# A change to a kernel

A Trainium2 kernel in Tile for eight cores. Each change is traced through the code before it is run; then its result is given, and at the end why.

## The inputs

From the reference program:

~~~python
kernel_name = 'mk_seq_postln_d1_jaxref_r8_39df27'
_drawn_inputs = setup_float32
def setup_float32(seed: int=0):
    np.random.seed(seed)
    _w = jnp.asarray
    def _L0_attn_setup():
        import jax, jax.numpy as jnp
        import numpy as np
        D_MODEL = 128
        NUM_HEADS = 16
        D_K = D_MODEL // NUM_HEADS
        ROPE_THETA = 10000.0
        def _apply_rope(t):
            S, dk = (t.shape[-2], t.shape[-1])
            inv_freq = 1.0 / ROPE_THETA ** (jnp.arange(0, dk, 2) / dk)
            angles = jnp.outer(jnp.arange(S), inv_freq)
            cos = jnp.repeat(jnp.cos(angles), 2, axis=-1).astype(t.dtype)
            sin = jnp.repeat(jnp.sin(angles), 2, axis=-1).astype(t.dtype)
            t_even = t[..., 0::2]
            t_odd = t[..., 1::2]
            t_rot = jnp.stack([-t_odd, t_even], axis=-1).reshape(t.shape)
            return t * cos + t_rot * sin
        key = jax.random.key(0)
        kx, kq, kk, kv, ko = jax.random.split(key, 5)
        B, S = (4, 256)
        std = (2.0 / (D_MODEL + D_MODEL)) ** 0.5
        def w(k):
            return jax.random.truncated_normal(k, -3.0, 3.0, (D_MODEL, D_MODEL), jnp.float32) * std
        return {'x': jax.random.normal(kx, (B, S, D_MODEL), jnp.float32), 'Wq': w(kq), 'Wk': w(kk), 'Wv': w(kv), 'Wo': w(ko)}
    _L0_attn_in = _L0_attn_setup()
    def _L0_ffn_setup():
        import jax, jax.numpy as jnp
        import numpy as np
        B, S, H, E, F = (2, 256, 128, 8, 512)
        key = jax.random.key(0)
        k1, k2, k3, k4 = jax.random.split(key, 4)
        h = jax.random.normal(k1, (B, S, H), dtype=jnp.float32)
        Wr = jax.random.normal(k2, (H, E), dtype=jnp.float32) / np.sqrt(H)
        W1 = jax.random.normal(k3, (E, H, F), dtype=jnp.float32) / np.sqrt(H)
        W2 = jax.random.normal(k4, (E, F, H), dtype=jnp.float32) / np.sqrt(F)
        return {'h': h, 'Wr': Wr, 'W1': W1, 'W2': W2}
    _L0_ffn_in = _L0_ffn_setup()
    _d = {'L0_attn_x': _L0_attn_in['x'], 'L0_attn_Wq': _L0_attn_in['Wq'], 'L0_attn_Wk': _L0_attn_in['Wk'], 'L0_attn_Wv': _L0_attn_in['Wv'], 'L0_attn_Wo': _L0_attn_in['Wo'], 'L0_ffn_Wr': _L0_ffn_in['Wr'], 'L0_ffn_W1': _L0_ffn_in['W1'], 'L0_ffn_W2': _L0_ffn_in['W2']}
    _x0 = _d['L0_attn_x']
    _d['L0_attn_x'] = jax.random.normal(jax.random.fold_in(jax.random.key(0), 1), (4, 1024, 128), dtype=_x0.dtype)
    del _x0
    return _d
def setup_float32(seed=0):
    import zlib
    import numpy as np
    out = dict(_drawn_inputs(seed))
    spreads = {}
    factors = {}
    for name, (base, spread) in spreads.items():
        noise = np.random.default_rng([zlib.crc32(name.encode()), seed]).standard_normal(out[name].shape)
        drawn = base * np.exp(spread * noise) if base else spread * noise
        out[name] = jnp.asarray(drawn.astype(out[name].dtype))
    for name, factor in factors.items():
        out[name] = (out[name] * factor).astype(out[name].dtype)
    return out
def setup_inputs():
    return {k: jnp.asarray(v).astype(jnp.bfloat16) for k, v in setup_float32(0).items()}
~~~

## The kernel

This version passes the check below. Lines that stand in the diff are not repeated here, as marked.

~~~python
import numpy as np
import ml_dtypes
# ... lines 3 to 50 stand in the diff
        tc.sbuf_pool(name="pp", bufs=4) as ppool,
        tc.psum_pool(name="psS", bufs=2) as psS,
        tc.psum_pool(name="psO", bufs=1) as psO,
        tc.psum_pool(name="psH", bufs=2) as psH,
        tc.psum_pool(name="psY", bufs=1) as psY,
# ... lines 56 to 306 stand in the diff
        ) as cc:
            for t in range(4):
                cc.remote_dma_broadcast_einops(
                    every[t][:], ot[t][:], remote_sem=cc.sems[t], repeat="R p f -> S p R f"
                )
# ... lines 312 to 317 stand in the diff
~~~

## The check

Each version is built for the chip and then run in the instruction-level simulator with its race detector on. The run must end, and the outputs must be finite and agree with the reference within bounds. A version can fail by a data race, a semaphore race, a deadlock, NaN or inf, wrong values, a read of memory that it has not written, or a refusal by the build. The simulator fills memory that was never written with NaN and refuses most reads of bytes that still belong to an earlier tile. Tile gives a tile its slot at its first write; tiles of one tag take their slots in the order in which the code first writes them, while other ready work may be reordered; a deadlock over slots is found when the kernel is built.

## Change 1, to the kernel above

~~~diff
--- before.py
+++ after.py
@@ -3,48 +3,50 @@
 from concourse import bass, mybir
 F32 = mybir.dt.float32
 BF = mybir.dt.bfloat16
-U32 = mybir.dt.uint32
+I32 = mybir.dt.int32
 A = mybir.AluOpType
 ACT = mybir.ActivationFunctionType
 X = mybir.AxisListType.X
+ET = mybir.EngineType
 S, D, H, DK, E, F = 1024, 128, 16, 8, 8, 512
 EPS = 1e-5
+SC = float(1.0 / np.sqrt(DK))
+BOUND = 60.0
+BOUND_BITS = int(np.float32(BOUND / SC).view(np.int32))
+NEG = -1e30
 def input_shard_spec():
     return {"L0_attn_x": (("core_a", "core_b"), None, None)}
 def _tables():
+    b = ml_dtypes.bfloat16
     inv = 1.0 / 10000.0 ** (np.arange(0, DK, 2) / DK)
     ang = np.outer(np.arange(S), inv)
-    cos = np.repeat(np.cos(ang), 2, axis=-1)
-    sin = np.repeat(np.sin(ang), 2, axis=-1)
-    cosT = np.tile(cos.T, (H, 1))
-    sinT = np.tile(sin.T, (H, 1))
-    tk = np.stack([cosT, sinT], axis=1)
+    cosT = np.tile(np.repeat(np.cos(ang), 2, axis=-1).T, (H, 1))
+    sinT = np.tile(np.repeat(np.sin(ang), 2, axis=-1).T, (H, 1))
+    rope = np.stack([np.stack([m.reshape(128, 4, 256)[:, t] for m in (cosT, sinT)], 1) for t in range(4)], 0)
     k = np.arange(128)[:, None]
     i = np.arange(64)[None, :]
-    own = np.zeros((2, 128, 2 * 512 + 64))
-    for c in range(2):
-        own[c, :, 0:512] = cosT[:, c::2]
-        own[c, :, 512:1024] = sinT[:, c::2]
-        own[c, :, 1024:1088] = np.where(2 * i + c >= k, 0.0, -1e5)
-    ident = np.eye(128)
-    hm = np.zeros((128, H, 128))
+    negm = np.stack([np.where(2 * i + c >= k, 0.0, NEG) for c in range(2)], 1)
+    q = np.arange(128)[:, None]
+    kk = np.arange(256)[None, :]
+    negq = np.stack([np.where(2 * q + c >= kk, 0.0, NEG) for c in range(2)], 1)
+    hm = np.zeros((128, H))
+    hm2 = np.zeros((128, H))
     for h in range(H):
-        hm[8 * h : 8 * h + 8, h, :] = 1.0
-    b = ml_dtypes.bfloat16
-    return tk.astype(b), own.astype(b), ident.astype(b), hm.astype(b)
+        hm[8 * h : 8 * h + 8, h] = 1.0
+        hm2[64 + h if h < 8 else h - 8, h] = 1.0
+    small = np.concatenate([np.eye(128), hm, negm.reshape(128, 128)], 1)
+    smallf = np.concatenate([np.eye(128), hm2], 1).astype(np.float32)
+    return rope.astype(b), small.astype(b), negq.astype(b), smallf
 def kernel(tc, ins, outs):
     nc = tc.nc
     x = ins["L0_attn_x"][0]
-    tk, own, ident, hm = _tables()
-    d_tk = nc.inline_tensor(tk, name="rope_k")
-    d_own = nc.inline_tensor(own, name="own_tabs")
-    d_id = nc.inline_tensor(ident, name="ident")
-    d_hm = nc.inline_tensor(hm, name="headmask")
-    d_idf = nc.inline_tensor(np.eye(128).astype(np.float32), name="identf")
-    pidp = nc.gpsimd.partition_id()
-    cpool = pidp % 2
-    pide = nc.tensor.partition_id()
-    cpe = pide % 2
+    rope, small, negq, smallf = _tables()
+    d_rope = nc.inline_tensor(rope, name="rope_tab")
+    d_small = nc.inline_tensor(small, name="small_tab")
+    d_negq = nc.inline_tensor(negq, name="negq_tab")
+    d_smallf = nc.inline_tensor(smallf, name="smallf_tab")
+    cpool = nc.gpsimd.partition_id() % 2
+    cpe = nc.tensor.partition_id() % 2
     with (
         tc.sbuf_pool(name="const", bufs=1) as cp,
         tc.sbuf_pool(name="work", bufs=2) as wp,
@@ -56,251 +58,418 @@
     ):
         x_sb = [cp.tile([128, 2, 128], BF, name=f"x_sb{t}") for t in range(4)]
         xv = x.rearrange("(t p c) d -> t p c d", t=4, c=2)
-        idb = cp.tile([128, 128], BF, name="idb")
+        smt = cp.tile([128, 272], BF, name="smt")
+        smf = cp.tile([128, 144], F32, name="smf")
         wq = cp.tile([128, 128], BF, name="wq")
         wk = cp.tile([128, 128], BF, name="wk")
         wv = cp.tile([128, 128], BF, name="wv")
         wo = cp.tile([128, 128], BF, name="wo")
         wr = cp.tile([128, E], BF, name="wr")
         wrf = cp.tile([128, E], F32, name="wrf")
-        idf = cp.tile([128, 128], F32, name="idf")
-        tkt = cp.tile([128, 2, 1024], BF, name="tkt")
-        ownt = cp.tile([128, 1088], BF, name="ownt")
-        hmt = cp.tile([128, H, 128], BF, name="hmt")
-        xo = cp.tile([128, 4, 128], BF, name="xo")
+        tab = [cp.tile([128, 2, 384], BF, name=f"tab{t}") for t in range(4)]
+        ngq = cp.tile([128, 2, 256], BF, name="ngq")
         w1 = cp.tile([128, E, 512], BF, name="w1")
         w2 = cp.tile([128, E, 4, 128], BF, name="w2")
+        idb = smt[:, 0:128]
+        hms = smt[:, 128:144]
+        idf = smf[:, 0:128]
+        hm2 = smf[:, 128:144]
         nc.sync.dma_start(out=x_sb[0][:], in_=xv[0])
         nc.scalar.dma_start(out=wk[:], in_=ins["L0_attn_Wk"][:, :])
-        nc.sync.dma_start(out=idb[:], in_=d_id[:, :])
+        nc.sync.dma_start(out=smt[:], in_=d_small[:, :])
         nc.scalar.dma_start(out=wq[:], in_=ins["L0_attn_Wq"][:, :])
-        nc.sync.dma_start(out=tkt[:], in_=d_tk[:, :, :])
-        nc.gpsimd.dma_start(
-            out=ownt[:], in_=d_own[bass.ds(cpool, 1), :, :].rearrange("o p f -> p (o f)")
-        )
+        nc.sync.dma_start(out=tab[0][:, :, 0:256], in_=d_rope[0])
         nc.sync.dma_start(out=x_sb[1][:], in_=xv[1])
+        nc.scalar.dma_start(out=wv[:], in_=ins["L0_attn_Wv"][:, :])
+        nc.sync.dma_start(out=tab[1][:, :, 0:256], in_=d_rope[1])
         nc.sync.dma_start(out=x_sb[2][:], in_=xv[2])
+        nc.sync.dma_start(out=tab[2][:, :, 0:256], in_=d_rope[2])
         nc.sync.dma_start(out=x_sb[3][:], in_=xv[3])
-        nc.scalar.dma_start(out=wv[:], in_=ins["L0_attn_Wv"][:, :])
-        nc.scalar.dma_start(out=hmt[:], in_=d_hm[:, :, :])
-        nc.gpsimd.dma_start(
-            out=xo[:],
-            in_=x.rearrange("(t p c) d -> p t c d", t=4, c=2)[:, :, bass.ds(cpool, 1), :].rearrange(
-                "p t o d -> p t (o d)"
-            ),
-        )
+        nc.sync.dma_start(out=tab[3][:, :, 0:256], in_=d_rope[3])
+        nc.sync.dma_start(out=ngq[:], in_=d_negq[:, :, :])
+        nc.sync.dma_start(out=smf[:], in_=d_smallf[:, :])
         nc.sync.dma_start(out=wo[:], in_=ins["L0_attn_Wo"][:, :])
         nc.sync.dma_start(out=wr[:], in_=ins["L0_ffn_Wr"][:, :])
-        nc.sync.dma_start(out=idf[:], in_=d_idf[:, :])
         nc.sync.dma_start(out=w1[:], in_=ins["L0_ffn_W1"].rearrange("e h f -> h e f"))
-        nc.sync.dma_start(out=w2[:], in_=ins["L0_ffn_W2"].rearrange("e (a p) h -> p e a h", p=128))
+        nc.sync.dma_start(out=w2[:], in_=ins["L0_ffn_W2"].rearrange("e (p a) h -> p e a h", a=4))
         kA = cp.tile([128, 1024], BF, name="kA")
         kB = cp.tile([128, 1024], BF, name="kB")
-        nc.gpsimd.memset(kA[64:128, :], 1.0)
-        nc.gpsimd.memset(kB[0:64, :], 1.0)
         vaug = cp.tile([128, 8, H, 9], BF, name="vaug")
-        nc.gpsimd.memset(vaug[:, :, :, 8:9], 1.0)
         pz = [cp.tile([128, H, 128], BF, name=f"pz{i}") for i in range(2)]
-        for i in range(2):
-            nc.gpsimd.memset(pz[i][:, :, 0:64], 0.0)
         wqr = cp.tile([128, 128], BF, name="wqr")
         wkr = cp.tile([128, 128], BF, name="wkr")
-        eps_t = cp.tile([128, 1], F32, name="eps_t")
         nhalf = cp.tile([128, 1], F32, name="nhalf")
-        nc.vector.memset(nhalf[:], -0.5)
-        for w, wrot in ((wk, wkr), (wq, wqr)):
-            a = w[:].rearrange("p (i two) -> p i two", two=2)
-            b = wrot[:].rearrange("p (i two) -> p i two", two=2)
-            nc.scalar.activation(b[:, :, 0:1], a[:, :, 1:2], ACT.Copy, scale=-1.0)
-            nc.scalar.activation(b[:, :, 1:2], a[:, :, 0:1], ACT.Copy)
-        nc.vector.tensor_copy(wrf[:], wr[:])
-        idbp = idb
+        e1 = cp.tile([128, 1], F32, name="e1")
+        negm = cp.tile([128, 64], BF, name="negm")
+        hmt = cp.tile([128, H, 128], BF, name="hmt")
+        dum = cp.tile([128, 512], BF, name="dum")
         xT = [cp.tile([128, 256], BF, name=f"xT{t}") for t in range(4)]
         qm = [cp.tile([128, H, 128], BF, name=f"qm{t}") for t in range(4)]
-        def setup(t):
+        am = [cp.tile([128, 3], F32, name=f"am{t}") for t in range(4)]
+        mk = [cp.tile([128, 1], F32, name=f"mk{t}") for t in range(4)]
+        flag = [cp.tile([1, 1], F32, name=f"flag{t}") for t in range(4)]
+        ot = [cp.tile([128, 128], BF, name=f"ot{t}") for t in range(4)]
+        every = [cp.tile([128, 8, 128], BF, name=f"every{t}") for t in range(4)]
+        def kq_step(t):
             pst = psH.tile([128, 2, 128], BF, name="pst", tag="h")
             for c in range(2):
-                nc.tensor.transpose(pst[:, c, :], x_sb[t][:, c, :], idbp[:])
-            nc.scalar.activation(xT[t][:].rearrange("d (n c) -> d c n", c=2), pst[:], ACT.Copy)
-            xn = xT[t][:]
-            psk = psS.tile([128, 1024], F32, name="psk", tag="s")
-            nc.tensor.matmul(psk[:, 0:256], wk[:], xn, start=True, stop=True)
-            nc.tensor.matmul(psk[:, 512:768], wkr[:], xn, start=True, stop=True)
-            t1 = wp.tile([128, 256], BF, name="t1")
-            t2 = wp.tile([128, 256], BF, name="t2")
+                nc.tensor.transpose(pst[:, c, :], x_sb[t][:, c, :], idb)
+            ev = nc.scalar.activation if t == 0 else None
+            if t == 0:
+                nc.scalar.activation(xT[t][:].rearrange("d (n c) -> d c n", c=2), pst[:], ACT.Copy)
+            else:
+                nc.vector.tensor_copy(xT[t][:].rearrange("d (n c) -> d c n", c=2), pst[:])
+        kqt = [None] * 4
+        def proj_step(t):
+            xq = xT[t][:, bass.ds(cpe, 128, step=2)]
+            p1 = psH.tile([128, 512], F32, name="p1", tag="h")
+            nc.tensor.matmul(p1[:, 0:256], wk[:], xT[t][:], start=True, stop=True)
+            nc.tensor.matmul(p1[:, 256:384], wq[:], xq, start=True, stop=True)
+            p2 = psH.tile([128, 512], F32, name="p2", tag="h")
+            nc.tensor.matmul(p2[:, 0:256], wkr[:], xT[t][:], start=True, stop=True)
+            nc.tensor.matmul(p2[:, 256:384], wqr[:], xq, start=True, stop=True)
+            t1 = wp.tile([128, 384], BF, name="t1")
+            t2 = wp.tile([128, 384], BF, name="t2")
+            nc.vector.tensor_tensor(t1[:], p1[:, 0:384], tab[t][:, 0, :], A.mult)
+            nc.vector.tensor_tensor(t2[:], p2[:, 0:384], tab[t][:, 1, :], A.mult)
+            kq = wp.tile([128, 384], BF, name="kq")
+            nc.vector.tensor_tensor(kq[:], t1[:], t2[:], A.add)
+            kqt[t] = kq
+        def amax_step(t):
+            kq = kqt[t]
+            nc.vector.tensor_reduce(
+                am[t][:], kq[:].rearrange("p (a n) -> p a n", a=3), X, A.max, apply_absolute_value=True
+            )
+            bq = wp.tile([128, 1], BF, name="bq")
+            if t == 0:
+                nc.vector.tensor_tensor(mk[t][:], am[t][:, 0:1], am[t][:, 1:2], A.max)
+            else:
+                nc.vector.scalar_tensor_tensor(
+                    mk[t][:], am[t][:, 0:1], am[t][:, 1:2], mk[t - 1][:], A.max, A.max
+                )
+            nc.vector.tensor_tensor(bq[:], mk[t][:], am[t][:, 2:3], A.mult)
+            pf = psY.tile([128, H], F32, name="pf", tag="y")
+            nc.tensor.matmul(pf[:], bq[:].broadcast_to([128, 128]), hms, start=True, stop=True)
+            return pf
+        def flag_step(t, pf):
+            nc.vector.tensor_reduce(flag[t][:], pf[0:1, :], X, A.max)
+        def copy_step(t):
+            kq = kqt[t]
             sl = slice(256 * t, 256 * t + 256)
-            nc.vector.tensor_tensor(t1[:], psk[:, 0:256], tkt[:, 0, sl], A.mult)
-            nc.vector.tensor_tensor(t2[:], psk[:, 512:768], tkt[:, 1, sl], A.mult)
-            nc.vector.tensor_tensor(kA[0:64, sl], t1[0:64, :], t2[0:64, :], A.add)
-            nc.vector.tensor_tensor(kB[64:128, sl], t1[64:128, :], t2[64:128, :], A.add)
-            psq = psS.tile([128, 1024], F32, name="psq", tag="s")
-            xq = xT[t][:, bass.ds(cpe, 128, step=2)]
-            nc.tensor.matmul(psq[:, 0:128], wq[:], xq, start=True, stop=True)
-            nc.tensor.matmul(psq[:, 512:640], wqr[:], xq, start=True, stop=True)
-            q1 = wp.tile([128, 128], BF, name="q1")
-            q2 = wp.tile([128, 128], BF, name="q2")
-            q3 = wp.tile([128, 128], BF, name="q3")
-            nc.vector.tensor_tensor(q1[:], psq[:, 0:128], ownt[:, 128 * t : 128 * t + 128], A.mult)
-            nc.vector.tensor_tensor(
-                q2[:], psq[:, 512:640], ownt[:, 512 + 128 * t : 640 + 128 * t], A.mult
+            if t == 0:
+                nc.scalar.activation(kA[0:64, sl], kq[0:64, 0:256], ACT.Copy)
+                nc.scalar.activation(kB[64:128, sl], kq[64:128, 0:256], ACT.Copy)
+            else:
+                nc.gpsimd.tensor_copy(kA[0:64, sl], kq[0:64, 0:256])
+                nc.gpsimd.tensor_copy(kB[64:128, sl], kq[64:128, 0:256])
+        def mask_step(t, half):
+            hs = slice(8 * half, 8 * half + 8)
+            eng = nc.vector if t <= 1 else nc.gpsimd
+            eng.tensor_tensor(
+                qm[t][:, hs, :], hmt[:, hs, :],
+                kqt[t][:, 256:384].unsqueeze(1).broadcast_to([128, 8, 128]), A.mult,
             )
-            nc.vector.tensor_tensor(q3[:], q1[:], q2[:], A.add)
-            eng = nc.vector if t == 0 else nc.gpsimd
-            eng.tensor_tensor(
-                qm[t][:], hmt[:], q3[:].unsqueeze(1).broadcast_to([128, H, 128]), A.mult
-            )
+        def v_step(t):
             psv = psH.tile([128, 2, H, 8], F32, name="psv", tag="h")
             for j in range(2):
                 nc.tensor.matmul(
                     psv[:, j, :, :].rearrange("p h d -> p (h d)"),
-                    xT[t][:, 128 * j : 128 * j + 128],
-                    wv[:],
-                    start=True,
-                    stop=True,
-                )
-            nc.vector.tensor_copy(vaug[:, 2 * t : 2 * t + 2, :, 0:8], psv[:])
-        negm = ownt[:, 1024:1088]
-        SC = float(1.0 / np.sqrt(DK))
-        def attn(t):
-            po = psO.tile([128, H, 9], F32, name="po", tag="o")
-            first = True
+                    xT[t][:, 128 * j : 128 * j + 128], wv[:], start=True, stop=True,
+                )
+            if t == 0:
+                nc.scalar.activation(vaug[:, 0:2, :, 0:8], psv[:], ACT.Copy)
+            else:
+                nc.vector.tensor_copy(vaug[:, 2 * t : 2 * t + 2, :, 0:8], psv[:])
+        def guard(t):
+            r = nc.values_load(
+                flag[t][0:1, 0:1].bitcast(I32), engines=[ET.PE, ET.DVE],
+                skip_runtime_bounds_check_because="any bit pattern is a valid outcome",
+            )
+            n = 256 * (t + 1)
+            with tc.If(r > BOUND_BITS, preferred_fallthrough_block=False):
+                mc = wp.tile([128, 128], F32, name="mc")
+                nc.vector.memset(mc[:], 0.0)
+                for h in range(H):
+                    kt = kA if h < 8 else kB
+                    ps = psS.tile([128, 1024], F32, name="ps", tag="s")
+                    for b0 in range(0, n, 512):
+                        nn = min(512, n - b0)
+                        last = b0 + nn == n
+                        nc.tensor.matmul(
+                            ps[:, b0 : b0 + nn], qm[t][:, h, :], kt[:, b0 : b0 + nn],
+                            start=True, stop=not last,
+                        )
+                        if last:
+                            nc.tensor.matmul(
+                                ps[:, n - 256 : n], idb, ngq[:, bass.ds(cpe, 1), :], start=False, stop=True
+                            )
+                    col = 64 + h if h < 8 else h - 8
+                    nc.vector.tensor_reduce(mc[:, col : col + 1], ps[:, 0:n], X, A.max)
+                mcb = wp.tile([128, 128], BF, name="mcb")
+                nc.vector.tensor_scalar(mcb[:], mc[:], -1.0, None, A.mult)
+                pm = psH.tile([128, 128], BF, name="pm", tag="h")
+                nc.tensor.transpose(pm[:], mcb[:], idb)
+                for h in range(H):
+                    nc.vector.scalar_tensor_tensor(
+                        qm[t][:, h, :], pm[:], hm2[:, h : h + 1], qm[t][:, h, :], A.mult, A.add
+                    )
+        chunks = []
+        for t in range(4):
             for kb in range(2 * t + 1):
                 for half in range(2):
-                    kt = kA if half == 0 else kB
-                    ps = psS.tile([128, 1024], F32, name="ps", tag="s")
-                    for g in range(2):
-                        h0 = 8 * half + 4 * g
-                        diag = kb == 2 * t
-                        o = ps[:, 512 * g : 512 * g + 512]
+                    chunks.append((t, kb, half))
+            chunks.append((t, 2 * t + 1, 2))
+        po = [None] * 4
+        pstile = {}
+        ptile = {}
+        def scores(ci):
+            t, kb, half = chunks[ci]
+            ps = psS.tile([128, 1024], F32, name="ps", tag="s")
+            ksl = slice(128 * kb, 128 * kb + 128)
+            if half < 2:
+                kt = kA if half == 0 else kB
+                diag = kb == 2 * t
+                for g in range(2):
+                    h0 = 8 * half + 4 * g
+                    o = ps[:, 512 * g : 512 * g + 512]
+                    nc.tensor.matmul(o, kt[:, ksl], qm[t][:, h0 : h0 + 4, :], start=True, stop=not diag)
+                    if diag:
                         nc.tensor.matmul(
-                            o, kt[:, 128 * kb : 128 * kb + 128], qm[t][:, h0 : h0 + 4, :],
-                            start=True, stop=not diag,
+                            o.rearrange("p (h n) -> p h n", h=4)[:, :, 0:64], idb,
+                            negm[:].unsqueeze(1).broadcast_to([128, 4, 64]), start=False, stop=True,
                         )
-                        if diag:
-                            nc.tensor.matmul(
-                                o.rearrange("p (h n) -> p h n", h=4)[:, :, 0:64],
-                                idb[:],
-                                negm.unsqueeze(1).broadcast_to([128, 4, 64]),
-                                start=False, stop=True,
-                            )
-                    p = ppool.tile([128, 8, 128], BF, name="p")
-                    nc.scalar.activation(p[:].rearrange("p h n -> p (h n)"), ps[:], ACT.Exp, scale=SC)
-                    for j in range(8):
-                        h = 8 * half + j
-                        nc.tensor.matmul(
-                            po[:, h, :], p[:, j, :], vaug[:, kb, h, :],
-                            start=first, stop=False, skip_group_check=True,
-                        )
-                        first = False
-            kb = 2 * t + 1
-            ps = psS.tile([128, 1024], F32, name="ps", tag="s")
-            for half in range(2):
-                kt = kA if half == 0 else kB
-                o = ps[:, 512 * half : 512 * half + 512]
+            else:
+                for g in range(2):
+                    kt = kA if g == 0 else kB
+                    o = ps[:, 512 * g : 512 * g + 512]
+                    nc.tensor.matmul(
+                        o, kt[:, ksl], qm[t][:, 8 * g : 8 * g + 8, 64:128], start=True, stop=False
+                    )
+                    nc.tensor.matmul(
+                        o.rearrange("p (h n) -> p h n", h=8), idb,
+                        negm[:].unsqueeze(1).broadcast_to([128, 8, 64]), start=False, stop=True,
+                    )
+            pstile[ci] = ps
+        def expo(ci):
+            t, kb, half = chunks[ci]
+            ps = pstile.pop(ci)
+            if half < 2:
+                p = ppool.tile([128, 8, 128], BF, name="p")
+                nc.scalar.activation(p[:].rearrange("p h n -> p (h n)"), ps[:], ACT.Exp, scale=SC)
+            else:
+                p = pz[t % 2]
+                nc.scalar.activation(
+                    p[:, :, 64:128], ps[:].rearrange("p (h n) -> p h n", h=16), ACT.Exp, scale=SC
+                )
+            ptile[ci] = p
+        def pv(ci):
+            t, kb, half = chunks[ci]
+            if kb == 0 and half == 0:
+                po[t] = psO.tile([128, H, 9], F32, name="po", tag="o")
+            p = ptile.pop(ci)
+            hh = range(8 * half, 8 * half + 8) if half < 2 else range(H)
+            for j, h in enumerate(hh):
                 nc.tensor.matmul(
-                    o, kt[:, 128 * kb : 128 * kb + 128], qm[t][:, 8 * half : 8 * half + 8, 64:128],
-                    start=True, stop=False,
-                )
-                nc.tensor.matmul(
-                    o.rearrange("p (h n) -> p h n", h=8), idb[:],
-                    negm.unsqueeze(1).broadcast_to([128, 8, 64]), start=False, stop=True,
-                )
-            p = pz[t % 2]
-            nc.scalar.activation(
-                p[:, :, 64:128], ps[:].rearrange("p (h n) -> p h n", h=16), ACT.Exp, scale=SC
-            )
-            for h in range(H):
-                nc.tensor.matmul(
-                    po[:, h, :], p[:, h, :], vaug[:, kb, h, :],
-                    start=False, stop=True, skip_group_check=True,
-                )
-            return po
-        def layernorm(src, dst_list, nm):
+                    po[t][:, h, :], p[:, j, :], vaug[:, kb, h, :],
+                    start=(kb == 0 and h == 0), stop=(half == 2), skip_group_check=True,
+                )
+        def ln_stats(src):
             st = wp.tile([128, 6], F32, name="st")
             nc.vector.bn_stats(st[:], src)
             mv = wp.tile([128, 2], F32, name="mv")
             nc.vector.bn_aggr(mv[:], st[:])
             ve = wp.tile([128, 1], F32, name="ve")
-            nc.gpsimd.tensor_scalar(ve[:], mv[:, 1:2], EPS, 1.0, A.add, A.mult)
+            nc.vector.tensor_scalar(ve[:], mv[:, 1:2], EPS, None, A.add)
             rs = wp.tile([128, 1], F32, name="rs")
             nc.gpsimd.tensor_tensor(rs[:], ve[:], nhalf[:], A.pow)
-            for dst in dst_list:
-                nc.vector.tensor_scalar(dst, src, mv[:, 0:1], rs[:], A.subtract, A.mult)
-        ot = [cp.tile([128, 128], BF, name=f"ot{t}") for t in range(4)]
-        def post(t, po):
-            rc = wp.tile([128, H, 1], F32, name="rc")
-            nc.vector.reciprocal(rc[:], po[:, :, 8:9])
-            on = wp.tile([128, H, 8], BF, name="on")
-            nc.vector.tensor_tensor(on[:], po[:, :, 0:8], rc[:].broadcast_to([128, H, 8]), A.mult)
-            pt = psY.tile([128, 128], BF, name="pt", tag="y")
-            nc.tensor.transpose(pt[:], on[:].rearrange("p h d -> p (h d)"), idb[:])
-            onT = wp.tile([128, 128], BF, name="onT")
-            nc.vector.tensor_copy(onT[:], pt[:])
-            py = psY.tile([128, 128], F32, name="py", tag="y")
-            nc.tensor.matmul(py[:], onT[:], wo[:], start=True, stop=False)
-            nc.tensor.matmul(py[:], idb[:], xo[:, t, :], start=False, stop=True)
-            h1 = wp.tile([128, 128], F32, name="h1")
-            layernorm(py[:], [h1[:]], "a")
-            ph = psY.tile([128, 128], F32, name="ph", tag="y")
-            nc.tensor.transpose(ph[:], h1[:], idf[:])
-            h1Tf = wp.tile([128, 128], F32, name="h1Tf")
-            h1T = wp.tile([128, 128], BF, name="h1T")
-            nc.vector.tensor_copy(h1T[:], ph[:])
-            nc.vector.tensor_copy(h1Tf[:], ph[:])
-            pl = psY.tile([128, E], F32, name="pl", tag="y")
-            nc.tensor.matmul(pl[:], h1Tf[:], wrf[:], start=True, stop=True)
-            lg = wp.tile([128, E], F32, name="lg")
-            nc.vector.tensor_copy(lg[:], pl[:])
-            m8 = wp.tile([128, 8], F32, name="m8")
-            nc.vector.max(m8[:], lg[:])
-            G = wp.tile([128, E], F32, name="G")
-            nm = wp.tile([128, 1], F32, name="nm")
-            nc.vector.tensor_scalar(nm[:], m8[:, 0:1], -1.0, None, A.mult)
-            ex = wp.tile([128, E], F32, name="ex")
-            nc.scalar.activation(ex[:], lg[:], ACT.Exp, bias=nm[:])
-            sel = wp.tile([128, E], F32, name="sel")
-            nc.vector.scalar_tensor_tensor(sel[:], lg[:], m8[:, 1:2], ex[:], A.is_ge, A.mult)
-            ss = wp.tile([128, 1], F32, name="ss")
-            nc.vector.tensor_reduce(ss[:], sel[:], X, A.add)
-            rss = wp.tile([128, 1], F32, name="rss")
-            nc.vector.reciprocal(rss[:], ss[:])
-            nc.vector.tensor_scalar(G[:], sel[:], rss[:], None, A.mult)
-            acc = h1
-            for e0 in range(0, E, 4):
-                hids = []
-                for e in range(e0, e0 + 4):
+            return mv, rs
+        def post_steps(t):
+            st = {}
+            def s1():
+                rc = wp.tile([128, H, 1], F32, name="rc")
+                nc.vector.reciprocal(rc[:], po[t][:, :, 8:9])
+                on = wp.tile([128, H, 8], BF, name="on")
+                nc.vector.tensor_tensor(on[:], po[t][:, :, 0:8], rc[:].broadcast_to([128, H, 8]), A.mult)
+                st["on"] = on
+            def s2():
+                pt = psH.tile([128, 128], BF, name="pt", tag="h")
+                nc.tensor.transpose(pt[:], st["on"][:].rearrange("p h d -> p (h d)"), idb)
+                onT = wp.tile([128, 128], BF, name="onT")
+                nc.vector.tensor_copy(onT[:], pt[:])
+                st["onT"] = onT
+            def s3():
+                py = psH.tile([128, 128], F32, name="py", tag="h")
+                nc.tensor.matmul(py[:], st["onT"][:], wo[:], start=True, stop=False)
+                nc.tensor.matmul(py[:], idb, x_sb[t][:, bass.ds(cpe, 1), :], start=False, stop=True)
+                st["mv"], st["rs"] = ln_stats(py[:])
+                st["py"] = py
+            def s4():
+                h1 = wp.tile([128, 128], F32, name="h1")
+                nc.vector.tensor_scalar(h1[:], st["py"][:], st["mv"][:, 0:1], st["rs"][:], A.subtract, A.mult)
+                st["h1"] = h1
+            def s5():
+                ph = psH.tile([128, 128], F32, name="ph", tag="h")
+                nc.tensor.transpose(ph[:], st["h1"][:], idf)
+                h1T = wp.tile([128, 128], BF, name="h1T")
+                nc.vector.tensor_copy(h1T[:], ph[:])
+                h1Tf = wp.tile([128, 128], F32, name="h1Tf")
+                nc.vector.tensor_copy(h1Tf[:], ph[:])
+                st["h1T"], st["h1Tf"] = h1T, h1Tf
+            def s6():
+                pl = psH.tile([128, E], F32, name="pl", tag="h")
+                nc.tensor.matmul(pl[:], st["h1Tf"][:], wrf[:], start=True, stop=True)
+                lg = wp.tile([128, E], F32, name="lg")
+                nc.vector.tensor_copy(lg[:], pl[:])
+                m8 = wp.tile([128, 8], F32, name="m8")
+                nc.vector.max(m8[:], lg[:])
+                d = wp.tile([128, 1], F32, name="d")
+                nc.vector.tensor_tensor(d[:], m8[:, 1:2], m8[:, 0:1], A.subtract)
+                ex = wp.tile([128, 1], F32, name="ex")
+                nc.gpsimd.tensor_tensor(ex[:], e1[:], d[:], A.pow)
+                st.update(lg=lg, m8=m8, ex=ex)
+            def s7():
+                ex, m8, lg = st["ex"], st["m8"], st["lg"]
+                den = wp.tile([128, 1], F32, name="den")
+                nc.vector.tensor_scalar(den[:], ex[:], 1.0, None, A.add)
+                w1_ = wp.tile([128, 1], F32, name="w1_")
+                nc.vector.reciprocal(w1_[:], den[:])
+                w2_ = wp.tile([128, 1], F32, name="w2_")
+                nc.vector.tensor_tensor(w2_[:], ex[:], w1_[:], A.mult)
+                dw = wp.tile([128, 1], F32, name="dw")
+                nc.vector.tensor_tensor(dw[:], w1_[:], w2_[:], A.subtract)
+                ga = wp.tile([128, E], F32, name="ga")
+                nc.vector.tensor_scalar(ga[:], lg[:], m8[:, 1:2], w2_[:], A.is_ge, A.mult)
+                gb = wp.tile([128, E], F32, name="gb")
+                nc.vector.tensor_scalar(gb[:], lg[:], m8[:, 0:1], dw[:], A.is_ge, A.mult)
+                G = wp.tile([128, E], F32, name="G")
+                nc.vector.tensor_tensor(G[:], ga[:], gb[:], A.add)
+                st["G"] = G
+                st["acc"] = st["h1"]
+            hid = {}
+            def f1(e):
+                def go():
                     phd = psH.tile([128, 4, 128], F32, name="phd", tag="h")
+                    w1v = w1[:, e, :].rearrange("h (p a) -> h a p", a=4)
                     for f in range(4):
-                        nc.tensor.matmul(
-                            phd[:, f, :], w1[:, e, 128 * f : 128 * f + 128], h1T[:], start=True, stop=True
+                        nc.tensor.matmul(phd[:, f, :], w1v[:, f, :], st["h1T"][:], start=True, stop=True)
+                    hd = wp.tile([128, 4, 128], BF, name="hd", bufs=4)
+                    if t == 3 and e % 2 == 1:
+                        nc.scalar.activation(hd[:], phd[:], ACT.Relu)
+                    else:
+                        nc.vector.tensor_scalar(hd[:], phd[:], 0.0, None, A.max)
+                    hid[e] = hd
+                return go
+            def f2(e):
+                def go():
+                    if e % 4 == 0:
+                        st["pe"] = psY.tile([128, 4, 128], F32, name="pe", tag="y")
+                    pe = st["pe"]
+                    hd = hid.pop(e)
+                    for f in range(4):
+                        nc.tensor.matmul(pe[:, e % 4, :], hd[:, f, :], w2[:, e, f, :], start=f == 0, stop=f == 3)
+                return go
+            def f3(e4):
+                def go():
+                    for j in range(4):
+                        e = 4 * e4 + j
+                        na = wp.tile([128, 128], F32, name="na")
+                        nc.vector.scalar_tensor_tensor(
+                            na[:], st["pe"][:, j, :], st["G"][:, e : e + 1], st["acc"][:], A.mult, A.add
                         )
-                    hid = wp.tile([128, 4, 128], BF, name=f"hid{e % 4}")
-                    nc.vector.tensor_scalar(hid[:], phd[:], 0.0, None, A.max)
-                    hids.append(hid)
-                pe = psY.tile([128, 4, 128], F32, name="pe", tag="y")
-                for j in range(4):
-                    for f in range(4):
-                        nc.tensor.matmul(
-                            pe[:, j, :], hids[j][:, f, :], w2[:, e0 + j, f, :], start=f == 0, stop=f == 3
-                        )
-                for j in range(4):
-                    na = wp.tile([128, 128], F32, name="na")
-                    nc.vector.scalar_tensor_tensor(
-                        na[:], pe[:, j, :], G[:, e0 + j : e0 + j + 1], acc[:], A.mult, A.add
+                        st["acc"] = na
+                return go
+            def s8():
+                st["mv"], st["rs"] = ln_stats(st["acc"][:])
+            def s9():
+                nc.vector.tensor_scalar(ot[t][:], st["acc"][:], st["mv"][:, 0:1], st["rs"][:], A.subtract, A.mult)
+            pe_ffn = [f1(0), f1(1), f2(0), f1(2), f2(1), f1(3), f2(2), f1(4), f2(3), f3(0), f1(5), f1(6),
+                      f2(4), f2(5), f1(7), f2(6), f2(7), f3(1), s8, s9]
+            return [s1], [s2, s3, s4, s5, s6, s7] + pe_ffn
+        with tc.manual_schedule(engines={ET.PE, ET.Activation, ET.DVE, ET.Pool}):
+            nc.vector.memset(dum[:], 0.0)
+            nc.gpsimd.memset(kA[64:128, :], 1.0)
+            nc.gpsimd.memset(kB[0:64, :], 1.0)
+            pw = psS.tile([128, 1024], F32, name="pw", tag="s")
+            for _ in range(5):
+                nc.tensor.matmul(pw[:, 0:512], dum[:, 0:128], dum[:], start=True, stop=True)
+            for w, wrot in ((wk, wkr), (wq, wqr)):
+                a = w[:].rearrange("p (i two) -> p i two", two=2)
+                b = wrot[:].rearrange("p (i two) -> p i two", two=2)
+                nc.vector.tensor_scalar(b[:, :, 0:1], a[:, :, 1:2], -1.0, None, A.mult)
+                nc.vector.tensor_copy(b[:, :, 1:2], a[:, :, 0:1])
+            nc.vector.memset(nhalf[:], -0.5)
+            nc.vector.memset(e1[:], float(np.e))
+            kq_step(0)
+            nc.scalar.activation(
+                hmt[:], hms.unsqueeze(2).broadcast_to([128, H, 128]), ACT.Copy
+            )
+            for t in range(4):
+                nc.gpsimd.tensor_copy(
+                    tab[t][:, :, 256:384], tab[t][:, :, bass.ds(cpool, 128, step=2)]
+                )
+                if t == 0:
+                    nc.gpsimd.tensor_copy(
+                        negm[:],
+                        smt[:, 144:272].rearrange("p (c n) -> p c n", c=2)[:, bass.ds(cpool, 1), :].rearrange(
+                            "p o n -> p (o n)"
+                        ),
                     )
-                    acc = na
-            layernorm(acc[:], [ot[t][:]], "b")
-        setup(0)
-        pos = [None] * 4
-        pos[0] = attn(0)
-        setup(1)
-        setup(2)
-        setup(3)
-        post(0, pos[0])
-        for t in range(1, 4):
-            pos[t] = attn(t)
-            post(t, pos[t])
-        every = [cp.tile([128, 8, 128], BF, name=f"every{t}") for t in range(4)]
+                    nc.gpsimd.memset(vaug[:, :, :, 8:9], 1.0)
+                    for i in range(2):
+                        nc.gpsimd.memset(pz[i][:, :, 0:64], 0.0)
+            proj_step(0)
+            pf = amax_step(0)
+            copy_step(0)
+            v_step(0)
+            mask_step(0, 0)
+            flag_step(0, pf)
+            mask_step(0, 1)
+            nc.vector.tensor_copy(wrf[:], wr[:])
+            guard(0)
+            pend = {}
+            def setup_fill(t):
+                def am_go():
+                    pend[t] = amax_step(t)
+                return [
+                    lambda: kq_step(t), lambda: proj_step(t), lambda: (copy_step(t), am_go()),
+                    lambda: (mask_step(t, 0), v_step(t)), lambda: (flag_step(t, pend[t]), mask_step(t, 1)),
+                ]
+            fillers = []
+            NCH = len(chunks)
+            first_of = {t: min(i for i, c in enumerate(chunks) if c[0] == t) for t in range(4)}
+            last_of = {t: max(i for i, c in enumerate(chunks) if c[0] == t) for t in range(4)}
+            fillers += setup_fill(1)
+            scores(0)
+            for i in range(NCH):
+                if i + 1 < NCH:
+                    tn = chunks[i + 1][0]
+                    if i + 1 == first_of[tn]:
+                        while fillers and tn == 1:
+                            fillers.pop(0)()
+                        guard(tn)
+                    scores(i + 1)
+                expo(i)
+                if i >= 1:
+                    pv(i - 1)
+                    tp = chunks[i - 1][0]
+                    if i - 1 == last_of[tp]:
+                        a, b = post_steps(tp)
+                        a[0]()
+                        if tp == 0:
+                            fillers = b[:6] + setup_fill(2) + b[6:]
+                        elif tp == 1:
+                            fillers = setup_fill(3) + fillers + b
+                        else:
+                            fillers = fillers + b
+                nf = 2
+                for _ in range(nf):
+                    if fillers:
+                        fillers.pop(0)()
+            pv(NCH - 1)
+            a, b = post_steps(3)
+            a[0]()
+            for f in fillers + b:
+                f()
         ov = outs[0].rearrange("b (t p c) d -> t p b (c d)", t=4, c=2)
         with tc.collective(
             replica_groups=[list(range(8))], shared_outs=[e[:] for e in every], sems=4
@@ -312,6 +481,4 @@
             for t in range(4):
                 cc.wait_inc(cc.sems[t], 16, acquire=[every[t][:]])
         for t in range(4):
-            nc.sync.dma_start(
-                out=ov[t], in_=every[t][:].rearrange("p (b c) d -> p b (c d)", c=2)
-            )
+            nc.sync.dma_start(out=ov[t], in_=every[t][:].rearrange("p (b c) d -> p b (c d)", c=2))
~~~

### Trace

**Step 1. Hunks in order.**
- Header and tables: adds `I32`, `ET`, `BOUND_BITS` and `NEG`. The tables become `rope`, `small` [128,272], `negq` [128,2,256] and `smallf` [128,144].
- Constants and loads: `smt`, `smf`, `tab[t]`, `ngq`. `xo`, `ownt`, `tkt` go. The `w2` layout becomes `(p a)`.
- Setup splits into `kq_step`, `proj_step`, `amax_step`, `copy_step`, `mask_step`, `v_step`, `flag_step`. PSUM tag "h" is shared, and `pf` takes tag "y".
- `guard(t)`: a runtime `If` on PE and DVE, with tags "s" and "h" inside.
- `scores`, `expo`, `pv` work over `chunks`; `post_steps` returns closures, with `pe` on tag "y".
- A `manual_schedule` over PE, Activation, DVE and Pool drives a filler list.
- The tail reflows one store.

**Step 2. PSUM space.** `psS` bufs=2 of [128,1024] F32 is 4 KiB each, so 4 banks. `psO` bufs=1 is 16·9·4 = 576 B, padded to 1 bank. `psH` bufs=2 is 2 banks at most 2 KiB each. `psY` bufs=1, whose largest tile `pe` [128,4,128] F32 is exactly 2 KiB, is 1 bank. The sum is 8 of 8 banks. It fits, with no slack in any tag.

**Step 3. Table shapes.** `small` joins 128 + 16 + 128 = 272 columns, matching `smt`. `smallf` is 128 + 16 = 144, matching `smf`. `rope[t]` is [128,2,256], loaded into `tab[t][:, :, 0:256]`; columns 256:384 come from a Pool copy at step 2 from `cpool`, issued before `proj_step(0)` reads `tab`. With `w2` as `(p a)`, hidden unit 4p+a sits at [p, a]; `w1v` uses the same `(p a) -> a p`, so the contraction order agrees.

**Step 4. Are masked rows and pads written?** `kA[64:128]` and `kB[0:64]` are set to 1.0 by the first Pool memsets. `pz[i][:, :, 0:64]` and the ones column of `vaug` are written in the `t == 0` branch. `negm` is copied there too. `hmt` is written by ACT before `mask_step(0, 0)`. In `guard`, `mc` is zeroed before the per-head columns are filled. These reads are all supplied.

**Step 5. The chunk numbering.** t=0 gives kb=0 with two halves plus one closing chunk: 0..2. t=1 gives 3·2+1 = 7: 3..9. t=2 gives 11: 10..20. t=3 gives 15: 21..35. So `first_of` = 0, 3, 10, 21 and `last_of` = 2, 9, 20, 35.

**Step 6. First trips.** Fillers start as the five items of `setup_fill(1)`. i=0 pops `kq_step(1)` and `proj_step(1)`. i=1 pops the copy/amax item and the mask/v item. i=2 meets `i + 1 == first_of[1]`, drains the flag item, then calls `guard(1)` and `scores(3)`. Every `kqt[1]`, `qm[1]` and `flag[1]` access is ready.

**Step 7. After tile 0.** i=3 runs `pv(2)`, then `s1`, and sets `fillers = b[:6] + setup_fill(2) + b[6:]`. Pops: i=3 s2, s3; i=4 s4, s5; i=5 s6, s7; i=6 kq, proj for t=2; i=7 copy/amax, mask/v; i=8 flag item, `f1(0)`; i=9 `f1(1)`, `f2(0)`. `guard(2)` comes at i=9 before those pops, when `flag[2]` already exists. Is `po` safe with one buffer? `s1` of tile 0 is issued at i=3, and `po[1]` is first written by `pv(3)` at i=4, so the reader precedes the new tile.

**Step 8. Tag "y" through that stretch.** `pf` for t=2 is written at i=7 and read by `flag_step` at i=8. Then `f2(0)` at i=9 executes `st["pe"] = psY.tile(...)` and writes `pe[:, 0, :]`. The pf slot is released by then. After i=9 the only "y" slot belongs to tile 0's `pe`. Its remaining users are `f2(1)`, `f2(2)`, `f2(3)`, which write columns 1, 2, 3, and `f3(0)`, which reads all four.

**Step 9. The next refill.** At i=10, `pv(9)` closes t=1 and the branch runs `fillers = setup_fill(3) + fillers + b`. The old list still holds 17 items, beginning `f1(2)`, `f2(1)`. The five setup items now stand in front. i=10 pops `kq_step(3)` and `proj_step(3)`; i=11 pops the copy item, whose `am_go` calls `amax_step(3)`. That does `pf = psY.tile([128, H], F32, name="pf", tag="y")` and a PE matmul into it.

Can this matmul get a slot? `psY` has `bufs=1`, held by `pe`. Release needs `f2(1)`, `f2(2)`, `f2(3)` on PE and `f3(0)` on DVE. Those PE matmuls are written later, from i=12 on, after `flag_step(3)` and `mask_step(3, 1)`.

**Step 10. Can reordering rescue it?** The whole loop lies under `tc.manual_schedule(engines={ET.PE, ET.Activation, ET.DVE, ET.Pool})`, whose name and engine list say that these engines keep the written order. PE then stands at the `pf` matmul, waiting for `pe` to be released, while the matmuls that finish `pe` stand behind it in the same PE stream. The cycle is PE on itself, independent of data or timing. Without a fixed order `f2(1)` could move ahead, but the context is there precisely to fix it. The definition of `manual_schedule` is not printed; this reading is the one assumption.

**Step 11. Remaining places.** `f1` keeps `hd` with bufs=4, and at most two are unread at i=10. `kq` has two slots, and `kqt[1]` is finished long before `kq` of t=3. `rs` and `ex` use Pool `pow` on SBUF operands only, so no Pool operand lies in PSUM. `pf` is read by DVE. The two projections in `p1` are complete one-matmul groups in disjoint columns, so the second `start` clearing bits loses no data. The router weights use e^(m2−m1), giving a two-way softmax; finite.

**Step 12. Weighing.** The slot cycle on "y" at i=11 holds on every run and is met when the kernel is built, before any value is computed. Nothing found precedes it; an operand refusal by the builder in the `values_load` or `If` path remains a smaller possibility. The forecast is a deadlock: `pf` of tile 3 waits for `pe` of tile 0, which cannot finish behind it.

Verdict before the run: it deadlocks (chance of passing: 8 in 100).

### Result

The version deadlocked.

~~~text
concourse.bass_interp.DeadlockException: Deadlock detected!
Tile pf_881 (needed by I-882, InstMatmult from kernel.py::152) is waiting for a slot of tag 'y' of pool 'psY' (bufs=1); all of that tag's slots are held by pe_815.
If the tiles on a line above must be live at the same time, raise bufs= for their tag or give some of them another tag.
Core 0, ins I-885, InstMatmult from kernel.py::175 deadlocked waiting for instruction I-882, InstMatmult from kernel.py::152 to start in instruction I-885
Core 0, ins I-886, InstMatmult from kernel.py::175 deadlocked waiting for instruction I-885, InstMatmult from kernel.py::175 to start in instruction I-886
Core 0, ins I-887, InstTensorCopy from kernel.py::182 deadlocked waiting for instruction I-886, InstMatmult from kernel.py::175 to complete in instruction I-887
Core 0, ins I-887, InstTensorCopy from kernel.py::182 deadlocked waiting for instruction I-885, InstMatmult from kernel.py::175 to complete in instruction I-887
Core 0, ins I-889, InstMatmult from kernel.py::235 deadlocked waiting for instruction I-886, InstMatmult from kernel.py::175 to start in instruction I-889
Core 0, ins I-890, InstMatmult from kernel.py::235 deadlocked waiting for instruction I-889, InstMatmult from kernel.py::235 to start in instruction I-890
Core 0, ins I-893, InstMatmult from kernel.py::272 deadlocked waiting for instruction I-890, InstMatmult from kernel.py::235 to start in instruction I-893
Core 0, ins I-894, InstMatmult from kernel.py::272 deadlocked waiting for instruction I-893, InstMatmult from kernel.py::272 to start in instruction I-894
Core 0, ins I-895, InstMatmult from kernel.py::272 deadlocked waiting for instruction I-894, InstMatmult from kernel.py::272 to start in instruction I-895
Core 0, ins I-895, InstMatmult from kernel.py::272 deadlocked waiting for instruction I-893, InstMatmult from concourse/kernel
~~~

## Trying a fix

Steps 9 and 10 found this fault: `pf_881` is tile 3's `pf`, and `pe_815` is tile 0's `pe`, holding the only slot of tag 'y'. I-882 at line 152 is the `pf` matmul. The lines at 175, 235 and 272 queue up behind it.

~~~diff
--- before.py
+++ after.py
@@ -149,5 +149,5 @@
                 )
             nc.vector.tensor_tensor(bq[:], mk[t][:], am[t][:, 2:3], A.mult)
-            pf = psY.tile([128, H], F32, name="pf", tag="y")
+            pf = psH.tile([128, H], F32, name="pf", tag="h")
             nc.tensor.matmul(pf[:], bq[:].broadcast_to([128, 128]), hms, start=True, stop=True)
             return pf
~~~

Only `pe` keeps tag "y", and each `f3` precedes the next `pe`. Tag "h" has two slots: while `pf` waits for `flag_step`, only `psv` is written there, and no guard or post step falls between. PSUM stays at 8 banks. At each guard `pf` is already read, so `pm` has a slot. The first deadlock may still hide a fault in the later guard, post or collective part, which keeps some doubt. Chance of passing: 82 in 100.

The patched version passed the check.

The pass confirms that moving `pf` to tag "h" removes the slot cycle, and that the build accepts the `values_load` and `If` path. The patched version was not run on a chip. The patch cures the fault and keeps the filler order. `pf` now shares two slots with the projection and FFN tiles, so that tag has less room. By the code, the refill after tile 1 could be mended instead, by placing `setup_fill(3)` behind tile 0's `f3(0)`; that version was not run.

## Why change 1 failed

A tile needs a free slot of its tag, and on an engine whose order is fixed the uses that free the slot must not stand behind the first write that waits for it. The slot rule comes from the check's terms and the message, the order from the code. Before the change `pf` did not exist, and each `pe` was filled and read within one run of `post`, with no refill that could put another tag "y" tile in between.

On a chip. The build stops while the instructions are being ordered, so no program exists and nothing reaches a chip.

The trace in hindsight. Steps 8 to 10 decided it.

Step 9 is false in one detail: "written later, from i=12 on". At i=12 the pops are the flag/mask item and `f1(2)`; `f2(1)` is first popped at i=13. The cycle is unaffected.

Step 10 rested on an assumption, since `manual_schedule` is not printed. The message supports it, because each later PE matmul waits for the one written before it to start. Step 12's doubt about the `values_load` or `If` path is settled too, because the patched version, which moves only `pf`, passes.

To carry over. When a kernel fixes engine order by hand and interleaves work from several tiles through a filler list, walk the list across each refill and check that no tile is requested while all slots of its tag are held by tiles whose remaining writes or reads stand behind that request in the fixed order, or wait for something behind it.
